# A change to a kernel

A Trainium2 kernel in raw Bass. Each change is traced through the code before it is run; then its result is given, and at the end why.

## The kernel

This version passes the check below. Parts that the changes do not touch are left out, as marked.

~~~python
from contextlib import ExitStack
import concourse.bass as bass
from concourse import mybir
P = 128
F32 = mybir.dt.float32
F32R = mybir.dt.float32r
ALU = mybir.AluOpType
ACT = mybir.ActivationFunctionType
AX = mybir.AxisListType
EPS = 1e-5
def flamingo_gated_block(
    nc: bass.Bass,
    x: bass.AP,
    ctx_in: bass.AP,
    g_xattn: bass.AP,
    g_ffn: bass.AP,
    Wq: bass.AP,
    bq: bass.AP,
    Wkv: bass.AP,
    bkv: bass.AP,
    Wo: bass.AP,
    bo: bass.AP,
# ... lines 23 to 29 left out
):
    B, L, D = x.shape
    M, C = ctx_in.shape[1:]
    ROUNDS, _, E = Wg.shape
    F = W1.shape[2]
    H = 16
    DH = D // H
    SCALE = float(DH) ** -0.5
    HQ = 32 // DH
    NQ = P // 32
    VW = DH + 2
    HS = 3
    PT = -(-H * M // P)
    N = B * L
    CH = 512
    NC = N // CH
    TC = CH // P
    NF = F // P
    BG = B // TC
    STEPS = ROUNDS * NC
    HM = HQ * M
    GATE_OPS = 11
    assert L == P and D == P and H == HQ * NQ and N % CH == 0 and F == NF * P and B % TC == 0
    tiles = [min(P, H * M - P * c) for c in range(PT)]
    head0 = [min(P * c // M, H - HS) for c in range(PT)]
    assert all((P * c + n - 1) // M < h + HS for c, (n, h) in enumerate(zip(tiles, head0)))
    TG = [(0, 4), (4, 8), (8, PT)]
    PVS = [(0, 3), (3, 6), (6, 8), (8, PT)]
    assert M <= P and C <= P and TC * M <= CH and F == CH and NF == 4 and STEPS == B
    with ExitStack() as stack:
        def sb(name, shape, dt=F32):
            return stack.enter_context(nc.sbuf_tensor(name, shape, dt))
        def sem(name):
            return stack.enter_context(nc.semaphore(name))
        ps = stack.enter_context(nc.psum_tensor("ps", [P, 8, CH], F32))
        ident = sb("ident", [P, P])
        head_at = sb("head_at", [P, NQ, HQ])
        head_mask = sb("head_mask", [P, HQ])
        before = sb("before", [P, E, E])
        after = sb("after", [P, E, E])
# ... lines 70 to 72 left out
        NCOL = E * NF + E + 2
# ... lines 74 to 102 left out
        xn = sb("xn", [P, B, D])
# ... lines 104 to 108 left out
        k_hi = sb("k_hi", [P, 2, HQ * M], F32R)
        k_lo = sb("k_lo", [P, 2, HQ * M], F32R)
        row_head = sb("row_head", [P, PT, H])
        v_st = sb("v_st", [P, 2, PT, HS * VW])
        shifted = sb("shifted", [P, NQ, HM])
        prob = sb("prob", [P, H * M])
        probT = sb("probT", [P, PT, L])
        mx = sb("mx", [P, H])
        rden = sb("rden", [P, H])
        o_n = sb("o_n", [P, D])
        oT_sb = sb("oT_sb", [P, L])
        cur = sb("cur", [P, N])
        xnT = cur
        lga = sb("lga", [P, TC, E])
        lg = sb("lg", [P, TC, E])
        beat_ge = sb("beat_ge", [P, TC, E, E])
        beat_gt = sb("beat_gt", [P, TC, E, E])
# ... lines 126 to 129 left out
        th = sb("th", [P, TC, E])
        wgt = sb("wgt", [P, TC, E])
        cw = sb("cw", [P, TC, E])
        out_sb = xn
        attention = ExitStack()
        def early(name, shape, dt=F32):
            return attention.enter_context(nc.sbuf_tensor(name, shape, dt))
        pick_f = early("pick_f", [M, H + 1, M])
        pick = early("pick", [M, (H + 1) * M], F32R)
        vaug = early("vaug", [M, B, H, VW])
        v_hi = early("v_hi", [M, B, H, VW], F32R)
        v_lo = early("v_lo", [M, B, H, VW], F32R)
        v_blk = early("v_blk", [P, PT, B, HS * VW])
        ctx_sb = early("ctx_sb", [M, B, C])
        ctxT = early("ctxT", [C, B * M])
        attention.close()
        contrib = sb("contrib", [P, 2, CH])
        cwb_sb = sb("cwb_sb", [P, 2, CH])
        x_lo = sb("x_lo", [P, CH], F32R)
# ... lines 149 to 163 left out
        cols_ready = sem("cols_ready")
        headmask_ready = sem("headmask_ready")
        tg_ready = sem("tg_ready")
        ones_ready = sem("ones_ready")
        bn_step = sem("bn_step")
        mv_ready = sem("mv_ready")
        veps_ready = sem("veps_ready")
# ... lines 171 to 177 left out
        v_stage = sem("v_stage")
        v_split = sem("v_split")
# ... lines 180 to 188 left out
        exp_done = sem("exp_done")
        pt_done = sem("pt_done")
        pt_moved = sem("pt_moved")
        pv_done = sem("pv_done")
        rden_done = sem("rden_done")
        on_done = sem("on_done")
        oT_done = sem("oT_done")
        oT_moved = sem("oT_moved")
        wo_done = sem("wo_done")
        x1_done = sem("x1_done")
        st_done = sem("st_done")
# ... lines 200 to 219 left out
        fin_done = sem("fin_done")
        SC = 0
        TB = 4
        OB = ps[:, 6, 0:H * VW]
        OT = ps[:, 7, 0:L]
        AO = ps[:, 7, L:L + D]
        YB = 4
        CWB = ps[:, 6, :]
        LG = ps[:, 7, 0:TC * ROUNDS * 2 * E]
        LG_N = ROUNDS * 2 * E
        WS = E * F // B
        J_W, J_CTX, J_K, J_V = 0, 1, 1 + BG, 1 + 2 * BG
        J_XN, J_Q = 1 + 3 * BG, 1 + 4 * BG
        J_VF = 1 + 5 * BG
        JOBS = J_VF + PT
        on_dve = [J_V <= j < J_XN or J_VF <= j for j in range(JOBS)]
        NG = len(TG)
        def moved(eng, j):
            n = sum(d == on_dve[j] for d in on_dve[:j + 1])
            eng.wait_ge(pre_dve if on_dve[j] else pre_act, n)
        def bank(j):
            return ps[:, j % 8, :]
        COLS = bank(J_CTX)[:, TC * M:TC * M + NCOL]
        x_v = x.rearrange("b l d -> l b d")
# ... lines 244 to 248 left out
        def _(sp):
            sp.dma_start(wq_in[:, :], Wq).then_inc(wproj_ld, 16)
            sp.dma_start(wk_in[:, :], kv_v[0].rearrange("h d c -> h d c")).then_inc(wproj_ld, 16)
            sp.dma_start(wv_in[:, :], kv_v[1].rearrange("h d c -> h d c")).then_inc(wproj_ld, 16)
            sp.dma_start(wo_in[:, :], Wo).then_inc(wproj_ld, 16)
            for c in range(BG):
                sp.dma_start(x_sb[:, TC * c:TC * c + TC, :],
                             x_v[:, TC * c:TC * c + TC, :]).then_inc(x_in[c], 16)
            sp.dma_start(wg_in[:, :, :], Wg.rearrange("r h e -> h r e")).then_inc(moe_ld, 16)
            sp.dma_start(w1_in[:, :].rearrange("h (e f) -> h e f", e=E),
                         W1.rearrange("e h f -> h e f")).then_inc(moe_ld, 16)
            sp.dma_start(w2_in[:, :].rearrange("p (e k h) -> p e k h", e=E, k=NF),
                         W2.rearrange("e (k p) h -> p e k h", p=P)).then_inc(moe_ld, 16)
            for c in range(NC):
                sp.wait_ge(fin_done, c + 1)
                sp.dma_start(out_v[:, TC * c:TC * c + TC, :],
                             out_sb[:, TC * c:TC * c + TC, :]).then_inc(out_st, 16)
            sp.wait_ge(out_st, 16 * NC)
        @block.gpsimd
        def _(pool):
# ... lines 269 to 296 left out
            def rstd_of(n):
                pool.wait_ge(mv_ready, B * n)
                nc.gpsimd.tensor_scalar(veps[:, :], mv[:, :, 1], EPS, None, ALU.add).then_inc(veps_ready, 1)
                pool.wait_ge(veps_ready, n)
                nc.gpsimd.tensor_tensor(rstd[:, :], veps[:, :], minus_half[:, :], ALU.pow).then_inc(rstd_ready, 1)
            rstd_of(1)
            headm = head_mask[:, :].unsqueeze(2).to_broadcast([P, HQ, M])
            def stage_k(b, s, first=False):
                if not first:
                    pool.wait_ge(scores_done, 2 * b - 2)
                pool.wait_ge(k_stage, 3 * b)
                kb = kT[:, bass.ds(b * M, M)].unsqueeze(1).to_broadcast([P, HQ, M])
                nc.gpsimd.tensor_tensor(k_f[:, :, :], kb, headm, ALU.mult).then_inc(k_stage, 1)
                nc.gpsimd.tensor_tensor(k_hi[:, s, :].rearrange("p (h m) -> p h m", m=M), kb, headm,
                                        ALU.mult).then_inc(k_stage, 1)
                pool.wait_ge(k_stage, 3 * b + 2)
                nc.gpsimd.tensor_tensor(k_lo[:, s, :], k_f[:, :, :].rearrange("p h m -> p (h m)"), k_hi[:, s, :].bitcast(F32),
                                        ALU.subtract).then_inc(k_stage, 1)
            def stage_v(b, s):
                pool.wait_ge(pv_done, NG * b)
                nc.gpsimd.tensor_copy(v_st[:, s, :, :], v_blk[:, :, bass.ds(b, 1), :]
                                      .rearrange("p c b v -> p c (b v)")).then_inc(v_stage, 1)
            def split_w(b):
                s = bass.ds(b * WS, WS)
                pool.wait_ge(w_hi, 2 * b + 2)
                nc.gpsimd.tensor_tensor(w1_lo[:, s], w1_in[:, s], w1_hi[:, s].bitcast(F32),
                                        ALU.subtract).then_inc(w_split, 1)
                nc.gpsimd.tensor_tensor(w2_lo[:, s], w2_in[:, s], w2_hi[:, s].bitcast(F32),
                                        ALU.subtract).then_inc(w_split, 1)
            pool.wait_ge(headmask_ready, 1)
            moved(pool, J_K + BG - 1)
            stage_k(0, 0, first=True)
# ... lines 329 to 331 left out
            nc.gpsimd.tensor_scalar(bo_row[:, :], bo_row[:, :], tgates[:, 0:1], None,
                                    ALU.mult).then_inc(xres_step, 1)
            pool.wait_ge(xres_step, 1)
            for c in range(BG):
                pool.wait_ge(x_in[c], 16)
            nc.gpsimd.tensor_tensor(xres[:, :, :], x_sb[:, :, :],
                                    bo_row[:, :].unsqueeze(1).to_broadcast([P, B, D]),
                                    ALU.add).then_inc(xres_step, 1)
            pool.wait_ge(moe_ld, 16 * 3)
            moved(pool, JOBS - 1)
            def stage(b, s, last=False):
                stage_v(b, s)
                split_w(b)
                if not last:
                    stage_k(b + 2, s)
# ... lines 347 to 354 left out
            UNITS = STEPS * E
# ... lines 356 to 363 left out
        def _(act):
# ... lines 365 to 408 left out
            def move_pt(b, g):
                first, end = TG[g]
                act.wait_ge(pt_done, NG * b + g + 1)
                act.wait_ge(pv_done, NG * b + g + 1)
                nc.scalar.activation(probT[:, first:end, :], ps[:, TB + g % 2, 0:(end - first) * L]
                                     .rearrange("p (c l) -> p c l", l=L), ACT.Copy).then_inc(pt_moved, 1)
            def move_oT(b):
                act.wait_ge(oT_done, b + 1)
                nc.scalar.activation(oT_sb[:, :], OT, ACT.Copy).then_inc(oT_moved, 1)
            def split_w(b):
                w = bass.ds(b * WS, WS)
                nc.scalar.activation(w1_hi[:, w], w1_in[:, w], ACT.Copy).then_inc(w_hi, 1)
                nc.scalar.activation(w2_hi[:, w], w2_in[:, w], ACT.Copy).then_inc(w_hi, 1)
            def exponentials(b, half, first=False):
                cols = slice(half * 2 * HM, (half + 1) * 2 * HM)
                act.wait_ge(sub_done, 2 * b + half + 1)
                if not first:
                    act.wait_ge(pt_done, NG * b)
                nc.scalar.activation(prob[:, cols], shifted[:, :, :].rearrange("p q n -> p (q n)")[:, cols],
                                     ACT.Exp, scale=SCALE).then_inc(exp_done, 1)
            def stage_q(b, s, first=False):
                if not first:
                    act.wait_ge(scores_done, 2 * b - 2)
                for q in range(NQ):
                    rows = slice(32 * q, 32 * q + 32)
                    t = nc.scalar.activation(q_hi[rows, s, q, :], qT[rows, bass.ds(b * L, L)], ACT.Copy)
                t.then_inc(q_hi_done, 1)
            def attend(b, s, first=False, scores=True, queries=True):
                if queries:
                    stage_q(b + 2, s)
                split_w(b)
                for g in range(NG):
                    move_pt(b, g)
                if not first:
                    move_oT(b - 1)
                if scores:
                    exponentials(b + 1, 0)
                    exponentials(b + 1, 1)
            moved(act, J_Q + BG - 1)
            act.wait_ge(q_zero, 2)
            stage_q(0, 0, first=True)
            stage_q(1, 1, first=True)
            act.wait_ge(moe_ld, 16 * 3)
            exponentials(0, 0, first=True)
            exponentials(0, 1, first=True)
            attend(0, 0, first=True)
            attend(1, 1)
            with act.Fori(1, B // 2 - 1) as j:
                attend(2 * j, 0)
                attend(2 * j + 1, 1)
            attend(B - 2, 0, queries=False)
            attend(B - 1, 1, scores=False, queries=False)
            move_oT(B - 1)
            for c in range(NC):
                act.wait_ge(curT_done, c + 1)
                nc.scalar.activation(cur[:, CH * c:CH * (c + 1)], ps[:, 4 + c, :], ACT.Copy).then_inc(cur_ready, TC)
            def gelu(n, e, k):
                act.wait_ge(w1_done, n + 1)
                act.wait_ge(lo_done, n + 1)
                nc.scalar.activation(g_sb[:, k, :], ps[:, k, :], ACT.Gelu_apprx_tanh,
                                     bias=b1_c[:, e * NF + k:e * NF + k + 1]).then_inc(gelu_done, 1)
            def high(n, u, e, k):
                act.wait_ge(gelu_done, n + NF + 1)
                act.wait_ge(y_done, u + 1)
                nc.scalar.activation(h_hi[:, e % 2, k, :], g_sb[:, k, :], ACT.Copy).then_inc(hi_act, 1)
            def hidden(u, e, gate=None):
                n = u * NF
                gelu(n, e, 0)
                gelu(n + 1, e, 1)
                high(n + 1, u, e, 1)
                if gate is not None:
                    act.wait_ge(gate_step, GATE_OPS * (gate + 1))
                    nc.scalar.activation(th[:, :, :], half_d[:, :, :], ACT.Tanh).then_inc(th_done, 1)
                gelu(n + 2, e, 2)
                gelu(n + 3, e, 3)
                high(n + 3, u, e, 3)
            def move_cwb(u, e):
                act.wait_ge(cwb_done, u + 1)
                act.wait_ge(y_read, u + 1)
                nc.scalar.activation(cwb_sb[:, e % 2, :], CWB, ACT.Copy).then_inc(cwb_moved, 1)
# ... lines 489 to 500 left out
        def _(dve):
            dve.sem_inc(lo_done, NF)
            dve.sem_inc(y_read, 2)
            nc.vector.memset(vaug[:, :, :, DH:VW], 1.0).then_inc(ones_ready, 1)
            nc.vector.memset(v_blk[:, PT - 1, :, :], 0.0).then_inc(ones_ready, 1)
            def aggregate():
                for b in range(B):
                    last = nc.vector.bn_aggr(mv[:, b, :], stats[:, b, :])
                    last.then_inc(mv_ready, 1)
            def normalise(src, n):
                dve.wait_ge(rstd_ready, n)
                for b in range(B):
                    nc.vector.tensor_scalar(xn[:, b, :], src[:, b, :], mv[:, b, 0:1], rstd[:, b:b + 1],
                                            ALU.subtract, ALU.mult).then_inc(xn_ready, 1)
            nc.vector.memset(q_hi[:, :, :, :].bitcast(F32), 0.0).then_inc(q_zero, 1)
            nc.vector.memset(q_lo[:, :, :, :].bitcast(F32), 0.0).then_inc(q_zero, 1)
            def stage_q(b, s):
                dve.wait_ge(q_hi_done, b + 1)
                for q in range(NQ):
                    rows = slice(32 * q, 32 * q + 32)
                    t = nc.vector.tensor_tensor(q_lo[rows, s, q, :], qT[rows, bass.ds(b * L, L)],
                                                q_hi[rows, s, q, :].bitcast(F32), ALU.subtract)
                t.then_inc(q_lo_done, 1)
# ... lines 524 to 530 left out
            nc.vector.tensor_reduce(head_mask[:, :], head_at[:, :, :].rearrange("p q h -> p h q"), AX.X,
                                    ALU.add).then_inc(headmask_ready, 1)
            dve.wait_ge(small_ld, 16 * 3)
            normalise(x_sb, 1)
            for c in range(BG):
                dve.wait_ge(pre_mm, J_V + c + 1)
                nc.vector.tensor_tensor(
                    vaug[:, TC * c:TC * (c + 1), :, 0:DH],
                    bank(J_V + c)[0:M, :].rearrange("m (b h d) -> m b h d", b=TC, h=H),
                    bv_row[0:M, :].rearrange("m (h d) -> m h d", h=H).unsqueeze(1).to_broadcast([M, TC, H, DH]),
                    ALU.add).then_inc(pre_dve, 1)
            dve.wait_ge(ones_ready, 2)
            dve.wait_ge(pre_dve, BG)
            nc.vector.tensor_copy(v_hi[:, :, :, :], vaug[:, :, :, :]).then_inc(v_split, 1)
            dve.wait_ge(v_split, 1)
            nc.vector.tensor_tensor(v_lo[:, :, :, :], vaug[:, :, :, :], v_hi[:, :, :, :].bitcast(F32),
                                    ALU.subtract).then_inc(v_split, 1)
            for c in range(PT):
                n, h = tiles[c], head0[c]
                dve.wait_ge(pre_mm, J_VF + c + 1)
                nc.vector.tensor_tensor(
                    v_blk[0:n, c, :, :].rearrange("p b (h v) -> p b h v", v=VW),
                    bank(J_VF + c)[0:n, 0:B * HS * VW].rearrange("p (b h v) -> p b h v", b=B, v=VW),
                    row_head[0:n, c, h:h + HS].unsqueeze(1).unsqueeze(3).to_broadcast([n, B, HS, VW]),
                    ALU.mult).then_inc(pre_dve, 1)
            moved(dve, J_Q + BG - 1)
            dve.wait_ge(q_zero, 2)
# ... lines 558 to 562 left out
            nc.vector.tensor_tensor(wg_s[:, :, 1, :], wg_in[:, :, :], wg_s[:, :, 0, :].bitcast(F32),
                                    ALU.subtract).then_inc(wg_split, 1)
            mx_v = mx[:, :].rearrange("p (q h) -> p q h", q=NQ)
            o_v = OB.rearrange("p (h v) -> p h v", v=VW)
            def shift(b, half, first=False):
                two = slice(2 * half, 2 * half + 2)
                scores = ps[:, SC + 2 * half:SC + 2 * half + 2, 0:HM].rearrange("p q (h m) -> p q h m", m=M)
                dve.wait_ge(scores_done, 2 * b + half + 1)
                nc.vector.tensor_reduce(mx_v[:, two, :], scores, AX.X, ALU.max).then_inc(mx_done, 1)
                dve.wait_ge(mx_done, 2 * b + half + 1)
                if not first:
                    dve.wait_ge(exp_done, 2 * b + half - 1)
                nc.vector.tensor_tensor(shifted[:, two, :].rearrange("p q (h m) -> p q h m", m=M), scores,
                                        mx_v[:, two, :].unsqueeze(3).to_broadcast([P, 2, HQ, M]),
                                        ALU.subtract).then_inc(sub_done, 1)
            def normalise_o(b):
                dve.wait_ge(pv_done, NG * b + 2 * NG)
                nc.vector.reciprocal(rden[:, :], o_v[:, :, DH]).then_inc(rden_done, 1)
                dve.wait_ge(rden_done, b + 1)
                nc.vector.tensor_tensor(o_n[:, :].rearrange("p (h d) -> p h d", h=H), o_v[:, :, 0:DH],
                                        rden[:, :].unsqueeze(2).to_broadcast([P, H, DH]),
                                        ALU.mult).then_inc(on_done, 1)
            def add_residual(b):
                row = bass.ds(b * D, D)
                dve.wait_ge(wo_done, b + 1)
                nc.vector.scalar_tensor_tensor(out=x1_sb[:, :, :].rearrange("p b d -> p (b d)")[:, row], in0=AO,
                                               scalar=tgates[:, 0:1],
                                               in1=xres[:, :, :].rearrange("p b d -> p (b d)")[:, row],
                                               op0=ALU.mult, op1=ALU.add).then_inc(x1_done, 1)
            def attend(b, s, scores=True, queries=True, values=True, residual=True):
                if scores:
                    shift(b + 1, 0)
                if values:
                    normalise_o(b - 1)
                if scores:
                    shift(b + 1, 1)
                if queries:
                    stage_q(b + 2, s)
                if residual:
                    add_residual(b - 2)
# ... lines 603 to 610 left out
                attend(2 * j + 1, 1)
            attend(B - 2, 0, queries=False)
            attend(B - 1, 1, scores=False, queries=False)
            attend(B, 0, scores=False, queries=False)
            add_residual(B - 1)
            dve.wait_ge(x1_done, B)
            for b in range(B):
                nc.vector.bn_stats(stats[:, b, :], x1_sb[:, b, :]).then_inc(bn_step, 1)
# ... lines 619 to 622 left out
            def split_x(i):
                cc = cur[:, bass.ds((i % NC) * CH, CH)]
                dve.wait_ge(cur_ready, TC * i + TC)
                dve.wait_ge(w1_done, E * NF * i)
                nc.vector.tensor_copy(x_hi[:, :], cc).then_inc(x_hi_done, 1)
                dve.wait_ge(x_hi_done, i + 1)
                nc.vector.tensor_tensor(x_lo[:, :], cc, x_hi[:, :].bitcast(F32), ALU.subtract).then_inc(x_split, 1)
            def lo(n, e, k):
                nc.vector.tensor_tensor(h_lo[:, e % 2, k, :], g_sb[:, k, :],
                                        h_hi[:, e % 2, k, :].bitcast(F32), ALU.subtract).then_inc(lo_done, 1)
            def split_hidden(u, e, pair):
                k = 2 * pair
                n = u * NF + k
                dve.wait_ge(gelu_done, n + NF + 1)
                dve.wait_ge(y_done, u + 1)
                nc.vector.tensor_copy(h_hi[:, e % 2, k, :], g_sb[:, k, :]).then_inc(hi_dve, 1)
                dve.wait_ge(hi_dve, 2 * u + pair + 1)
                lo(n, e, k)
                dve.wait_ge(hi_act, 2 * u + pair + 1)
                lo(n + 1, e, k + 1)
            def share(u, e):
                dve.wait_ge(y_done, u + 3)
                dve.wait_ge(cwb_moved, u + 2)
                dve.wait_ge(cur_ready, B + u - 1)
                nc.vector.scalar_tensor_tensor(out=contrib[:, e % 2, :], in0=ps[:, YB + e % 2, :],
                                               scalar=b2_c[:, e:e + 1], in1=cwb_sb[:, e % 2, :],
                                               op0=ALU.add, op1=ALU.mult).then_inc(y_read, 1)
            def router(i):
                t = [GATE_OPS * i]
                def step(ins):
                    t[0] = t[0] + 1
                    ins.then_inc(gate_step, 1)
                def settle():
                    dve.wait_ge(gate_step, t[0])
# ... lines 657 to 687 left out
            def weights(i):
                dve.wait_ge(th_done, i + 1)
                nc.vector.tensor_scalar(wgt[:, :, :], th[:, :, :], 0.5, 0.5, ALU.mult,
                                        ALU.add).then_inc(wgt_done, 1)
                dve.wait_ge(wgt_done, i + 1)
                dve.wait_ge(cwb_moved, E * i + 1)
                nc.vector.scalar_tensor_tensor(out=cw[:, :, :], in0=rank[:, :, :], scalar=2.0,
                                               in1=wgt[:, :, :], op0=ALU.is_lt, op1=ALU.mult).then_inc(cw_ready, 1)
            def unit(i, e, last=False):
                u = i * E + e
                if e == E - 1 and not last:
                    router(i + 1)
                if not (last and e == E - 1):
                    split_hidden(u + 1, (e + 1) % E, 0)
                    if e == E - 2 and not last:
                        split_x(i + 1)
                    split_hidden(u + 1, (e + 1) % E, 1)
                if e == E - 1 and not last:
                    weights(i + 1)
                share(u, e)
# ... lines 708 to 724 left out
        def _(pe):
# ... lines 726 to 766 left out
            for c in range(BG):
                j = J_Q + c
                moved(pe, j - 8)
                moved(pe, J_XN + c)
                mm(bank(j), wT[:, 0, :], xnT[:, CH * c:CH * (c + 1)], start=True, stop=True).then_inc(pre_mm, 1)
            pe.wait_ge(v_split, 2)
            pe.wait_ge(pick_ready, 1)
            for c in range(PT):
                j = J_VF + c
                n, h = tiles[c], slice(head0[c], head0[c] + HS)
                moved(pe, j - 8)
                for m, v in enumerate((v_hi, v_lo)):
                    t = mm(bank(j)[0:n, 0:B * HS * VW].rearrange("p (b x) -> p b x", b=B), pick[:, P * c:P * c + n],
                           v[:, :, h, :].rearrange("m b h v -> m b (h v)"), start=m == 0, stop=m == 1)
                t.then_inc(pre_mm, 1)
            def scores(b, s, q, first=False):
                if q == 0:
                    pe.wait_ge(q_lo_done, b + 1)
                    pe.wait_ge(k_stage, 3 * b + 3)
                if q % 2 == 0 and not first:
                    pe.wait_ge(sub_done, 2 * b - 1 + q // 2)
                passes = ((q_hi, k_hi), (q_hi, k_lo), (q_lo, k_hi))
                for n, (qs, ks) in enumerate(passes):
                    t = mm(ps[:, SC + q, 0:HM], qs[:, s, q, :], ks[:, s, :], start=n == 0, stop=n == len(passes) - 1)
                if q % 2 == 1:
                    t.then_inc(scores_done, 1)
            def transpose_probs(b, g):
                pe.wait_ge(exp_done, 2 * b + (1 if TG[g][1] * P <= 2 * HM else 2))
                pe.wait_ge(pt_moved, NG * b + NG + (1 if g == 2 else 0))
                for k, c in enumerate(range(*TG[g])):
                    t = tr(ps[0:tiles[c], TB + g % 2, k * L:(k + 1) * L], prob[:, P * c:P * c + tiles[c]], ident[:, :])
                t.then_inc(pt_done, 1)
            def weigh_values(b, s, first, end):
                if first == 0:
                    pe.wait_ge(v_stage, b + 1)
                    pe.wait_ge(on_done, b)
                for c in range(first, end):
                    for g, tg in enumerate(TG):
                        if c == tg[0]:
                            pe.wait_ge(pt_moved, NG * b + g + NG + 1)
                    n, h = tiles[c], head0[c]
                    t = mm(OB[:, h * VW:(h + HS) * VW], probT[0:n, c, :], v_st[0:n, s, c, :],
                           start=c == 0, stop=c == PT - 1, skip_group_check=True)
                    if any(c == tg[1] - 1 for tg in TG):
                        t.then_inc(pv_done, 1)
            def transpose_o(b, first=False):
                pe.wait_ge(on_done, b + 1)
                if not first:
                    pe.wait_ge(x1_done, b)
                tr(OT, o_n[:, :], ident[:, :]).then_inc(oT_done, 1)
            def project_o(b):
                pe.wait_ge(oT_moved, b + 1)
                mm(AO, oT_sb[:, :], wT[:, 3, :], start=True, stop=True).then_inc(wo_done, 1)
            def attend(b, s, logits=True, values=True, project=True, probs=True):
                for q in range(NQ):
                    if logits:
                        scores(b + 1, 1 - s, q)
                    if q == 1 and project:
                        project_o(b - 2)
                    if values:
                        weigh_values(b - 1, 1 - s, *PVS[q])
                if probs:
                    for g in range(NG):
                        transpose_probs(b, g)
                if values:
                    transpose_o(b - 1, first=not project)
            moved(pe, JOBS - 1)
            for q in range(NQ):
                scores(0, 0, q, first=True)
# ... lines 836 to 840 left out
            attend(B - 2, 0)
            attend(B - 1, 1, logits=False)
            attend(B, 0, logits=False, probs=False)
            project_o(B - 1)
            pe.wait_ge(x1_done, B)
            for b in range(B):
                pe.wait_ge(xn_ready, B + b + 1)
# ... lines 848 to 850 left out
            def logits(i):
                pe.wait_ge(x_split, i + 1)
                pe.wait_ge(gate_step, GATE_OPS * i)
                for t in range(TC):
                    o = LG[:, t * LG_N:(t + 1) * LG_N]
                    wg = wg_s[:, :, :, :].rearrange("p r s e -> p (r s e)")
                    mm(o, x_hi[:, t * P:(t + 1) * P], wg, start=True, stop=False)
                    m = mm(o, x_lo[:, t * P:(t + 1) * P], wg, start=False, stop=True)
                m.then_inc(logits_done, 1)
            def up(u, e):
                for k in range(NF):
                    n = u * NF + k
                    w = slice(e * F + k * P, e * F + (k + 1) * P)
                    pe.wait_ge(gelu_done, n + 1)
                    mm(ps[:, k, :], w1_hi[:, w], x_hi[:, :], start=True, stop=False)
                    mm(ps[:, k, :], w1_hi[:, w], x_lo[:, :], start=False, stop=False)
                    mm(ps[:, k, :], w1_lo[:, w], x_hi[:, :], start=False, stop=True).then_inc(w1_done, 1)
            def spread(u, i, e):
                if e == 0:
                    pe.wait_ge(cw_ready, i + 1)
                pe.wait_ge(cwb_moved, u + 1)
                for t in range(TC):
                    m = tr(CWB[:, t * P:(t + 1) * P], cw[:, t, e:e + 1].to_broadcast([P, P]), ident[:, :])
                m.then_inc(cwb_done, 1)
            def down(u, e):
                pe.wait_ge(y_read, u + 1)
                yb = ps[:, YB + e % 2, :]
                for k in range(NF):
                    w = slice((e * NF + k) * D, (e * NF + k + 1) * D)
                    pe.wait_ge(lo_done, u * NF + k + NF + 1)
                    hh, hl = h_hi[:, e % 2, k, :], h_lo[:, e % 2, k, :]
                    mm(yb, w2_hi[:, w], hh, start=k == 0, stop=False)
                    mm(yb, w2_hi[:, w], hl, start=False, stop=False)
                    m = mm(yb, w2_lo[:, w], hh, start=False, stop=k == NF - 1)
                m.then_inc(y_done, 1)
# ... lines 886 to 910 left out
_INS = ["x", "ctx_768", "g_xattn", "g_ffn", "L0_xattn_Wq", "L0_xattn_bq", "L0_xattn_Wkv", "L0_xattn_bkv",
        "L0_xattn_Wo", "L0_xattn_bo", "L0_ffn_Wg", "L0_ffn_bg", "L0_ffn_W1", "L0_ffn_b1", "L0_ffn_W2", "L0_ffn_b2"]
def kernel(**inputs):
# ... lines 914 to 919 left out
    for name in _INS:
        a = _np.ascontiguousarray(inputs[name])
        arrays[f"in_{name}_dram"] = a
        args.append(nc.dram_tensor(f"in_{name}_dram", a.shape, _mybir.dt.from_np(a.dtype), kind="ExternalInput").ap())
    x = inputs["x"]
    args.append(nc.dram_tensor("out_0_dram", x.shape, _mybir.dt.float32, kind="ExternalOutput").ap())
# ... lines 926 to 929 left out
~~~

## The check

Each version is built for the chip and then run in the instruction-level simulator with its race detector on. The run must end, and the outputs must be finite and agree with the reference within bounds. A version can fail by a data race, a semaphore race, a deadlock, NaN or inf, wrong values, a read of memory that it has not written, or a refusal by the build. The simulator fills memory that was never written with NaN and refuses most reads of bytes that still belong to an earlier tile.

## Change 1, to the kernel above

~~~diff
--- before.py
+++ after.py
@@ -37,9 +37,9 @@
     SCALE = float(DH) ** -0.5
     HQ = 32 // DH
     NQ = P // 32
-    VW = DH + 2
-    HS = 3
     PT = -(-H * M // P)
+    HS = 4
+    H2 = 2 * P // M
     N = B * L
     CH = 512
     NC = N // CH
@@ -51,8 +51,11 @@
     GATE_OPS = 11
     assert L == P and D == P and H == HQ * NQ and N % CH == 0 and F == NF * P and B % TC == 0
     tiles = [min(P, H * M - P * c) for c in range(PT)]
-    head0 = [min(P * c // M, H - HS) for c in range(PT)]
-    assert all((P * c + n - 1) // M < h + HS for c, (n, h) in enumerate(zip(tiles, head0)))
+    head0 = [H2 * (c // 2) + c % 2 for c in range(PT)]
+    heads = [min(HS, H - h) for h in head0]
+    assert PT % 2 == 0 and all(h <= P * c // M and (P * c + n - 1) // M < h + k
+                               for c, (n, h, k) in enumerate(zip(tiles, head0, heads)))
+    VS = 2 * P + H2 * DH
     TG = [(0, 4), (4, 8), (8, PT)]
     PVS = [(0, 3), (3, 6), (6, 8), (8, PT)]
     assert M <= P and C <= P and TC * M <= CH and F == CH and NF == 4 and STEPS == B
@@ -109,16 +112,30 @@
         k_hi = sb("k_hi", [P, 2, HQ * M], F32R)
         k_lo = sb("k_lo", [P, 2, HQ * M], F32R)
         row_head = sb("row_head", [P, PT, H])
-        v_st = sb("v_st", [P, 2, PT, HS * VW])
+        v_st = sb("v_st", [P, 2, (PT + 2) * P])
         shifted = sb("shifted", [P, NQ, HM])
         prob = sb("prob", [P, H * M])
         probT = sb("probT", [P, PT, L])
         mx = sb("mx", [P, H])
+        den = sb("den", [P, H])
         rden = sb("rden", [P, H])
-        o_n = sb("o_n", [P, D])
+        rT_sb = sb("rT_sb", [P, L])
         oT_sb = sb("oT_sb", [P, L])
         cur = sb("cur", [P, N])
         xnT = cur
+        out_sb = xn
+        attention = ExitStack()
+        def early(name, shape, dt=F32):
+            return attention.enter_context(nc.sbuf_tensor(name, shape, dt))
+        pick_f = early("pick_f", [M, H + 1, M])
+        pick = early("pick", [M, (H + 1) * M], F32R)
+        v_sb = early("v_sb", [M, B, H, DH])
+        v_hi = early("v_hi", [M, B, H, DH], F32R)
+        v_lo = early("v_lo", [M, B, H, DH], F32R)
+        v_blk = early("v_blk", [P, PT, B, HS * DH])
+        ctx_sb = early("ctx_sb", [M, B, C])
+        ctxT = early("ctxT", [C, B * M])
+        attention.close()
         lga = sb("lga", [P, TC, E])
         lg = sb("lg", [P, TC, E])
         beat_ge = sb("beat_ge", [P, TC, E, E])
@@ -130,19 +147,6 @@
         th = sb("th", [P, TC, E])
         wgt = sb("wgt", [P, TC, E])
         cw = sb("cw", [P, TC, E])
-        out_sb = xn
-        attention = ExitStack()
-        def early(name, shape, dt=F32):
-            return attention.enter_context(nc.sbuf_tensor(name, shape, dt))
-        pick_f = early("pick_f", [M, H + 1, M])
-        pick = early("pick", [M, (H + 1) * M], F32R)
-        vaug = early("vaug", [M, B, H, VW])
-        v_hi = early("v_hi", [M, B, H, VW], F32R)
-        v_lo = early("v_lo", [M, B, H, VW], F32R)
-        v_blk = early("v_blk", [P, PT, B, HS * VW])
-        ctx_sb = early("ctx_sb", [M, B, C])
-        ctxT = early("ctxT", [C, B * M])
-        attention.close()
         contrib = sb("contrib", [P, 2, CH])
         cwb_sb = sb("cwb_sb", [P, 2, CH])
         x_lo = sb("x_lo", [P, CH], F32R)
@@ -164,7 +168,7 @@
         cols_ready = sem("cols_ready")
         headmask_ready = sem("headmask_ready")
         tg_ready = sem("tg_ready")
-        ones_ready = sem("ones_ready")
+        fill_done = sem("fill_done")
         bn_step = sem("bn_step")
         mv_ready = sem("mv_ready")
         veps_ready = sem("veps_ready")
@@ -190,10 +194,11 @@
         pt_done = sem("pt_done")
         pt_moved = sem("pt_moved")
         pv_done = sem("pv_done")
+        den_done = sem("den_done")
         rden_done = sem("rden_done")
-        on_done = sem("on_done")
-        oT_done = sem("oT_done")
-        oT_moved = sem("oT_moved")
+        rT_done = sem("rT_done")
+        rT_moved = sem("rT_moved")
+        oT_ready = sem("oT_ready")
         wo_done = sem("wo_done")
         x1_done = sem("x1_done")
         st_done = sem("st_done")
@@ -220,8 +225,8 @@
         fin_done = sem("fin_done")
         SC = 0
         TB = 4
-        OB = ps[:, 6, 0:H * VW]
-        OT = ps[:, 7, 0:L]
+        OT = ps[:, 6, 0:L]
+        RT = ps[:, 7, 0:L]
         AO = ps[:, 7, L:L + D]
         YB = 4
         CWB = ps[:, 6, :]
@@ -237,6 +242,8 @@
         def moved(eng, j):
             n = sum(d == on_dve[j] for d in on_dve[:j + 1])
             eng.wait_ge(pre_dve if on_dve[j] else pre_act, n)
+        def slot(c):
+            return c % 2 * (PT // 2) + c // 2
         def bank(j):
             return ps[:, j % 8, :]
         COLS = bank(J_CTX)[:, TC * M:TC * M + NCOL]
@@ -314,8 +321,12 @@
                                         ALU.subtract).then_inc(k_stage, 1)
             def stage_v(b, s):
                 pool.wait_ge(pv_done, NG * b)
-                nc.gpsimd.tensor_copy(v_st[:, s, :, :], v_blk[:, :, bass.ds(b, 1), :]
-                                      .rearrange("p c b v -> p c (b v)")).then_inc(v_stage, 1)
+                for odd in range(2):
+                    at = odd * (P + DH)
+                    nc.gpsimd.tensor_copy(
+                        v_st[:, s, at:at + PT // 2 * VS].rearrange("p (c w) -> p c w", w=VS)[:, :, 0:HS * DH],
+                        v_blk[:, odd * (PT // 2):(odd + 1) * (PT // 2), bass.ds(b, 1), :]
+                        .rearrange("p c b v -> p c (b v)")).then_inc(v_stage, 1)
             def split_w(b):
                 s = bass.ds(b * WS, WS)
                 pool.wait_ge(w_hi, 2 * b + 2)
@@ -339,6 +350,7 @@
                                     ALU.add).then_inc(xres_step, 1)
             pool.wait_ge(moe_ld, 16 * 3)
             moved(pool, JOBS - 1)
+            pool.wait_ge(fill_done, 2)
             def stage(b, s, last=False):
                 stage_v(b, s)
                 split_w(b)
@@ -412,9 +424,10 @@
                 act.wait_ge(pv_done, NG * b + g + 1)
                 nc.scalar.activation(probT[:, first:end, :], ps[:, TB + g % 2, 0:(end - first) * L]
                                      .rearrange("p (c l) -> p c l", l=L), ACT.Copy).then_inc(pt_moved, 1)
-            def move_oT(b):
-                act.wait_ge(oT_done, b + 1)
-                nc.scalar.activation(oT_sb[:, :], OT, ACT.Copy).then_inc(oT_moved, 1)
+            def move_rT(b):
+                act.wait_ge(rT_done, b + 1)
+                act.wait_ge(oT_ready, b)
+                nc.scalar.activation(rT_sb[:, :], RT, ACT.Copy).then_inc(rT_moved, 1)
             def split_w(b):
                 w = bass.ds(b * WS, WS)
                 nc.scalar.activation(w1_hi[:, w], w1_in[:, w], ACT.Copy).then_inc(w_hi, 1)
@@ -424,6 +437,7 @@
                 act.wait_ge(sub_done, 2 * b + half + 1)
                 if not first:
                     act.wait_ge(pt_done, NG * b)
+                    act.wait_ge(den_done, b)
                 nc.scalar.activation(prob[:, cols], shifted[:, :, :].rearrange("p q n -> p (q n)")[:, cols],
                                      ACT.Exp, scale=SCALE).then_inc(exp_done, 1)
             def stage_q(b, s, first=False):
@@ -433,17 +447,16 @@
                     rows = slice(32 * q, 32 * q + 32)
                     t = nc.scalar.activation(q_hi[rows, s, q, :], qT[rows, bass.ds(b * L, L)], ACT.Copy)
                 t.then_inc(q_hi_done, 1)
-            def attend(b, s, first=False, scores=True, queries=True):
+            def attend(b, s, scores=True, queries=True):
                 if queries:
                     stage_q(b + 2, s)
                 split_w(b)
                 for g in range(NG):
                     move_pt(b, g)
-                if not first:
-                    move_oT(b - 1)
                 if scores:
                     exponentials(b + 1, 0)
                     exponentials(b + 1, 1)
+                move_rT(b)
             moved(act, J_Q + BG - 1)
             act.wait_ge(q_zero, 2)
             stage_q(0, 0, first=True)
@@ -451,14 +464,13 @@
             act.wait_ge(moe_ld, 16 * 3)
             exponentials(0, 0, first=True)
             exponentials(0, 1, first=True)
-            attend(0, 0, first=True)
+            attend(0, 0)
             attend(1, 1)
             with act.Fori(1, B // 2 - 1) as j:
                 attend(2 * j, 0)
                 attend(2 * j + 1, 1)
             attend(B - 2, 0, queries=False)
             attend(B - 1, 1, scores=False, queries=False)
-            move_oT(B - 1)
             for c in range(NC):
                 act.wait_ge(curT_done, c + 1)
                 nc.scalar.activation(cur[:, CH * c:CH * (c + 1)], ps[:, 4 + c, :], ACT.Copy).then_inc(cur_ready, TC)
@@ -501,8 +513,8 @@
         def _(dve):
             dve.sem_inc(lo_done, NF)
             dve.sem_inc(y_read, 2)
-            nc.vector.memset(vaug[:, :, :, DH:VW], 1.0).then_inc(ones_ready, 1)
-            nc.vector.memset(v_blk[:, PT - 1, :, :], 0.0).then_inc(ones_ready, 1)
+            nc.vector.memset(v_blk[:, PT - 1, :, :], 0.0).then_inc(fill_done, 1)
+            nc.vector.memset(v_st[:, :, :], 0.0).then_inc(fill_done, 1)
             def aggregate():
                 for b in range(B):
                     last = nc.vector.bn_aggr(mv[:, b, :], stats[:, b, :])
@@ -535,23 +547,23 @@
             for c in range(BG):
                 dve.wait_ge(pre_mm, J_V + c + 1)
                 nc.vector.tensor_tensor(
-                    vaug[:, TC * c:TC * (c + 1), :, 0:DH],
+                    v_sb[:, TC * c:TC * (c + 1), :, :],
                     bank(J_V + c)[0:M, :].rearrange("m (b h d) -> m b h d", b=TC, h=H),
                     bv_row[0:M, :].rearrange("m (h d) -> m h d", h=H).unsqueeze(1).to_broadcast([M, TC, H, DH]),
                     ALU.add).then_inc(pre_dve, 1)
-            dve.wait_ge(ones_ready, 2)
             dve.wait_ge(pre_dve, BG)
-            nc.vector.tensor_copy(v_hi[:, :, :, :], vaug[:, :, :, :]).then_inc(v_split, 1)
+            nc.vector.tensor_copy(v_hi[:, :, :, :], v_sb[:, :, :, :]).then_inc(v_split, 1)
             dve.wait_ge(v_split, 1)
-            nc.vector.tensor_tensor(v_lo[:, :, :, :], vaug[:, :, :, :], v_hi[:, :, :, :].bitcast(F32),
+            nc.vector.tensor_tensor(v_lo[:, :, :, :], v_sb[:, :, :, :], v_hi[:, :, :, :].bitcast(F32),
                                     ALU.subtract).then_inc(v_split, 1)
+            dve.wait_ge(fill_done, 1)
             for c in range(PT):
-                n, h = tiles[c], head0[c]
+                n, h, k = tiles[c], head0[c], heads[c]
                 dve.wait_ge(pre_mm, J_VF + c + 1)
                 nc.vector.tensor_tensor(
-                    v_blk[0:n, c, :, :].rearrange("p b (h v) -> p b h v", v=VW),
-                    bank(J_VF + c)[0:n, 0:B * HS * VW].rearrange("p (b h v) -> p b h v", b=B, v=VW),
-                    row_head[0:n, c, h:h + HS].unsqueeze(1).unsqueeze(3).to_broadcast([n, B, HS, VW]),
+                    v_blk[0:n, slot(c), :, 0:k * DH].rearrange("p b (h v) -> p b h v", v=DH),
+                    bank(J_VF + c)[0:n, 0:B * k * DH].rearrange("p (b h v) -> p b h v", b=B, v=DH),
+                    row_head[0:n, c, h:h + k].unsqueeze(1).unsqueeze(3).to_broadcast([n, B, k, DH]),
                     ALU.mult).then_inc(pre_dve, 1)
             moved(dve, J_Q + BG - 1)
             dve.wait_ge(q_zero, 2)
@@ -563,7 +575,6 @@
             nc.vector.tensor_tensor(wg_s[:, :, 1, :], wg_in[:, :, :], wg_s[:, :, 0, :].bitcast(F32),
                                     ALU.subtract).then_inc(wg_split, 1)
             mx_v = mx[:, :].rearrange("p (q h) -> p q h", q=NQ)
-            o_v = OB.rearrange("p (h v) -> p h v", v=VW)
             def shift(b, half, first=False):
                 two = slice(2 * half, 2 * half + 2)
                 scores = ps[:, SC + 2 * half:SC + 2 * half + 2, 0:HM].rearrange("p q (h m) -> p q h m", m=M)
@@ -575,13 +586,18 @@
                 nc.vector.tensor_tensor(shifted[:, two, :].rearrange("p q (h m) -> p q h m", m=M), scores,
                                         mx_v[:, two, :].unsqueeze(3).to_broadcast([P, 2, HQ, M]),
                                         ALU.subtract).then_inc(sub_done, 1)
+            def denominators(b):
+                dve.wait_ge(exp_done, 2 * b + 2)
+                nc.vector.tensor_reduce(den[:, :], prob[:, :].rearrange("p (h m) -> p h m", m=M), AX.X,
+                                        ALU.add).then_inc(den_done, 1)
+                dve.wait_ge(den_done, b + 1)
+                dve.wait_ge(rT_done, b)
+                nc.vector.reciprocal(rden[:, :], den[:, :]).then_inc(rden_done, 1)
             def normalise_o(b):
                 dve.wait_ge(pv_done, NG * b + 2 * NG)
-                nc.vector.reciprocal(rden[:, :], o_v[:, :, DH]).then_inc(rden_done, 1)
-                dve.wait_ge(rden_done, b + 1)
-                nc.vector.tensor_tensor(o_n[:, :].rearrange("p (h d) -> p h d", h=H), o_v[:, :, 0:DH],
-                                        rden[:, :].unsqueeze(2).to_broadcast([P, H, DH]),
-                                        ALU.mult).then_inc(on_done, 1)
+                dve.wait_ge(rT_moved, b + 1)
+                dve.wait_ge(wo_done, b)
+                nc.vector.tensor_tensor(oT_sb[:, :], OT, rT_sb[:, :], ALU.mult).then_inc(oT_ready, 1)
             def add_residual(b):
                 row = bass.ds(b * D, D)
                 dve.wait_ge(wo_done, b + 1)
@@ -589,13 +605,15 @@
                                                scalar=tgates[:, 0:1],
                                                in1=xres[:, :, :].rearrange("p b d -> p (b d)")[:, row],
                                                op0=ALU.mult, op1=ALU.add).then_inc(x1_done, 1)
-            def attend(b, s, scores=True, queries=True, values=True, residual=True):
+            def attend(b, s, scores=True, queries=True, values=True, residual=True, sums=True):
                 if scores:
                     shift(b + 1, 0)
+                if sums:
+                    denominators(b)
+                if scores:
+                    shift(b + 1, 1)
                 if values:
                     normalise_o(b - 1)
-                if scores:
-                    shift(b + 1, 1)
                 if queries:
                     stage_q(b + 2, s)
                 if residual:
@@ -611,7 +629,7 @@
                 attend(2 * j + 1, 1)
             attend(B - 2, 0, queries=False)
             attend(B - 1, 1, scores=False, queries=False)
-            attend(B, 0, scores=False, queries=False)
+            attend(B, 0, scores=False, queries=False, sums=False)
             add_residual(B - 1)
             dve.wait_ge(x1_done, B)
             for b in range(B):
@@ -773,10 +791,10 @@
             pe.wait_ge(pick_ready, 1)
             for c in range(PT):
                 j = J_VF + c
-                n, h = tiles[c], slice(head0[c], head0[c] + HS)
+                n, h = tiles[c], slice(head0[c], head0[c] + heads[c])
                 moved(pe, j - 8)
                 for m, v in enumerate((v_hi, v_lo)):
-                    t = mm(bank(j)[0:n, 0:B * HS * VW].rearrange("p (b x) -> p b x", b=B), pick[:, P * c:P * c + n],
+                    t = mm(bank(j)[0:n, 0:B * heads[c] * DH].rearrange("p (b x) -> p b x", b=B), pick[:, P * c:P * c + n],
                            v[:, :, h, :].rearrange("m b h v -> m b (h v)"), start=m == 0, stop=m == 1)
                 t.then_inc(pre_mm, 1)
             def scores(b, s, q, first=False):
@@ -798,38 +816,38 @@
                 t.then_inc(pt_done, 1)
             def weigh_values(b, s, first, end):
                 if first == 0:
-                    pe.wait_ge(v_stage, b + 1)
-                    pe.wait_ge(on_done, b)
+                    pe.wait_ge(v_stage, 2 * b + 2)
+                    pe.wait_ge(oT_ready, b)
                 for c in range(first, end):
                     for g, tg in enumerate(TG):
                         if c == tg[0]:
                             pe.wait_ge(pt_moved, NG * b + g + NG + 1)
-                    n, h = tiles[c], head0[c]
-                    t = mm(OB[:, h * VW:(h + HS) * VW], probT[0:n, c, :], v_st[0:n, s, c, :],
-                           start=c == 0, stop=c == PT - 1, skip_group_check=True)
+                    n = tiles[c]
+                    t = mm(OT, v_st[0:n, s, c * P:(c + 1) * P], probT[0:n, c, :], start=c == 0, stop=c == PT - 1)
                     if any(c == tg[1] - 1 for tg in TG):
                         t.then_inc(pv_done, 1)
-            def transpose_o(b, first=False):
-                pe.wait_ge(on_done, b + 1)
+            def transpose_rden(b, first=False):
+                pe.wait_ge(rden_done, b + 1)
                 if not first:
-                    pe.wait_ge(x1_done, b)
-                tr(OT, o_n[:, :], ident[:, :]).then_inc(oT_done, 1)
-            def project_o(b):
-                pe.wait_ge(oT_moved, b + 1)
+                    pe.wait_ge(x1_done, b - 1)
+                    pe.wait_ge(rT_moved, b)
+                tr(RT, rden[:, :].unsqueeze(2).to_broadcast([P, H, DH]), ident[:, :]).then_inc(rT_done, 1)
+            def project_o(b, last=False):
+                pe.wait_ge(oT_ready, b + 1)
+                pe.wait_ge(rT_moved, b + (1 if last else 2))
                 mm(AO, oT_sb[:, :], wT[:, 3, :], start=True, stop=True).then_inc(wo_done, 1)
             def attend(b, s, logits=True, values=True, project=True, probs=True):
                 for q in range(NQ):
                     if logits:
                         scores(b + 1, 1 - s, q)
-                    if q == 1 and project:
+                    if q == 2 and project:
                         project_o(b - 2)
                     if values:
                         weigh_values(b - 1, 1 - s, *PVS[q])
                 if probs:
                     for g in range(NG):
                         transpose_probs(b, g)
-                if values:
-                    transpose_o(b - 1, first=not project)
+                    transpose_rden(b, first=not project)
             moved(pe, JOBS - 1)
             for q in range(NQ):
                 scores(0, 0, q, first=True)
@@ -841,7 +859,7 @@
             attend(B - 2, 0)
             attend(B - 1, 1, logits=False)
             attend(B, 0, logits=False, probs=False)
-            project_o(B - 1)
+            project_o(B - 1, last=True)
             pe.wait_ge(x1_done, B)
             for b in range(B):
                 pe.wait_ge(xn_ready, B + b + 1)
~~~

### Trace

1. Hunks in order.
 - Constants: `HS = 4`, `H2`, `VS`, new `head0`/`heads`; `VW` is gone.
 - SBUF: `v_st` becomes `[P, 2, (PT + 2) * P]`; `den` and `rT_sb` arrive, `o_n` leaves; the `early` stack moves before `lga`; `vaug` becomes `v_sb`.
 - Semaphores: `fill_done`, `den_done`, `rT_done`, `rT_moved` and `oT_ready` replace `ones_ready`, `on_done`, `oT_done` and `oT_moved`.
 - PSUM: `OT` is in bank 6, `RT` and `AO` in bank 7.
 - Pool: `stage_v` makes two copies, and before the first `stage` Pool waits for `fill_done` 2.
 - ACT: `move_rT` ends `attend`; `exponentials` adds a `den_done` wait.
 - DVE: memsets, the V build, `denominators`, `normalise_o`, and the order inside `attend`.
 - PE: V jobs, `weigh_values`, `transpose_rden`, `project_o` at q == 2, and a tail call `project_o(B - 1, last=True)`.

2. Sizes. D = 128 and H = 16 give DH = 8, HQ = 4, NQ = 4, TC = 4. The input shapes are not printed. `TG` and the even-PT assert need PT = 10, which M = 77 fits; B = 16 fits `NC` banks from 4 and 16*4*8 = 512 columns. With M = 77, H2 = 3 and `head0` = 0,1,3,4,6,7,9,10,12,13, with `heads` 4 everywhere but 3 for c = 9. Tile 5 covers heads 8 to 9 inside 7..10; tile 7 covers 11 to 13 inside 10..13; tile 9 covers 14 to 15 inside 13..15. The assert holds.

3. Does the strided `v_st` layout land each head at its own column? VS = 256 + 24 = 280. Even c = 2i must start at 256i + 24i = 280i. Odd c must start at 128(2i+1) + 8(3i+1) = 280i + 136, and `at` = P + DH = 136. The odd slice ends at 136 + 1400 = 1536 = 12 * 128, exactly the buffer. Tile 8 writes 1120..1151, ending at its block edge. Tile 9 writes 1256..1287; the last 8 columns fall outside block 9, and nothing reads them.

4. Does any matmul read unwritten `v_st` or `v_blk`? `memset(v_st)` covers both slots before `pool.wait_ge(fill_done, 2)`. `slot(9)` = 5 + 4 = 9 = PT - 1, the slot the other memset zeroes, so rows 80..127 and columns 24..31 are zero. Other slots are filled fully by n = 128, k = 4. `fill_done` 1 precedes the DVE overwrite.

5. V jobs: the output is 16*32 = 512 fp32, one bank and at most 512 columns. `moved(pe, j - 8)` guards bank reuse. The moving view `h v` is contiguous. `v_stage` now rises 2 per b and the wait is `2 * b + 2`, which matches.

6. Space. `v_st` grows from 2400 to 12288 bytes, while the early group falls from 73512 to roughly 68648 if C = 128. Many allocations are left out, so no total can be formed. Moving `early` adds only the `lga`..`cw` group to its overlays; the printed ones are router-time buffers, touched after `cur_ready`, when attention is over.

7. Arithmetic. `OT` = v_st.T @ probT is [D, L]. `rden` broadcast over DH and transposed gives `RT` [D, L]. Their product feeds `project_o` as `oT_sb`. The DVE multiply takes one PSUM input (`OT`) and one SBUF input. The values agree with the old route.

8. `prob` now has a second reader. `denominators(b)` waits for `exp_done` 2b+2, and `exponentials(b+1)` waits for `den_done` b+1. `den_done` b+1 needs only exp b, so there is no cycle. `rden` is rewritten only after `rT_done` b.

9. Is bank 7 ordered on middle trips? Take b = 5. `transpose_rden(5)` waits `x1_done` 4, so `add_residual(3)` has finished reading `AO`, and `rT_moved` 5. `project_o(4)` in the next `attend` waits `rT_moved` 6, so ACT has left the bank. `add_residual(4)` ends before `transpose_rden(6)` through `x1_done` 5. Overwriting `AO` is thus protected by the `transpose_rden` standing between two projections.

10. First trips. `transpose_rden(1, first=True)`, if lines 836-840 call it with project off, lacks the `rT_moved` wait. Can it overwrite `RT` under `move_rT(0)`? `transpose_probs(1, 2)` before it waits `pt_moved` 3+3+1 = 7, reached by `move_pt(1, 0)`. That follows `move_rT(0)` on ACT, whose queue is strict FIFO per the Trainium skill's PSUM page. This one is closed.

11. Deadlock on a middle trip: `normalise_o(b-1)` waits `wo_done` b-1, which `project_o(b-2)` gives at q == 2 of PE `attend(b)`. That needs `oT_ready` b-1 from the previous DVE trip and `rT_moved` b from the previous ACT trip. Then `add_residual(b-2)` gives `x1_done` b-1 for `transpose_rden(b)`. It makes progress.

12. Last trip, B = 16. The removed `transpose_o(15)` carried `x1_done` 15 before the old `project_o(15)`. What stands there now? PE runs `attend(16, logits=False, probs=False)`: `project_o(14)` at q == 2 writes `AO` and raises `wo_done` to 15, then the remaining values run. `probs=False` skips `transpose_rden`. Next comes `project_o(15, last=True)`, waiting only `oT_ready` 16 and `rT_moved` 16. `pe.wait_ge(x1_done, B)` comes after that matmul.

13. DVE in `attend(16)`: `normalise_o(15)` raises `oT_ready` to 16, and after it `add_residual(14)` reads `AO` and raises `x1_done` to 15. So `oT_ready` 16 comes before that read. `rT_moved` 16 comes from `move_rT(15)` on ACT, which waits for `rT_done` 16 and `oT_ready` 15, neither of which implies `x1_done` 15. No wait orders the PE write of `AO` for b = 15 after the DVE read for b = 14. Same bytes, ps bank 7 columns 128..255, all quadrants.

14. Could timing hide it? Both start from the completion of `normalise_o(15)`: DVE goes straight to `add_residual(14)`, since `wo_done` 15 is already met, while PE is released by the same increment. The accesses overlap or at best stay unordered. The Trainium skill's PSUM page also counts a TensorE write with a VectorE read of one bank and quadrant as a collision.

15. Weighing. Layout, fills, prob reuse and the loop interior all close. The tail loses the `x1_done` wait on every schedule, while space stays uncertain. The forecast is a race on `AO` between `project_o(B - 1)` and `add_residual(B - 2)`.

Verdict before the run: it fails with a data race (chance of passing: 7 in 100).

### Result

The version was refused by the build.

~~~text
AssertionError: matmul: the stationary operand (lhsT) lowers to [[16, 128], [1, 16], [0, 8]], which must be a [K, M] pattern with exactly one free dimension (got 3 dims including the partition dim); slice or rearrange lhsT so its free dims merge (the compiler back end: "RHS AP can only have one free dimension")
  line 742, in flamingo_gated_block: @block.tensor
  line 854, in _: attend(0, 0, values=False, project=False)
  line 850, in attend: transpose_rden(b, first=not project)
  line 834, in transpose_rden: tr(RT, rden[:, :].unsqueeze(2).to_broadcast([P, H, DH]), ident[:, :]).then_inc(rT_done, 1)
~~~

## Trying a fix

The message rejects the lhsT of `tr(RT, ...)` in `transpose_rden`, reached from `attend(0, 0, values=False, project=False)`. Its pattern holds 128 partitions of pitch 16, 16 heads of step 1 and 8 copies of step 0. Steps 1 and 0 cannot merge, so two free dimensions remain where one is allowed. The change introduced this broadcast; step 7 checked only its values. A repair must supply 128 contiguous reciprocals, while the [P, 1] broadcast in `spread` has one free dimension and may stay. Widening `rden` to [P, D] lets the existing reciprocal repeat each head DH times, under the same `rden_done` and `rT_done` waits. Steps 12 to 14 also show the tail overwriting `AO` before `add_residual(14)` has read it; `project_o(15, last=True)` needs `x1_done` 15.

~~~diff
--- before.py
+++ after.py
@@ -119,5 +119,5 @@
         mx = sb("mx", [P, H])
         den = sb("den", [P, H])
-        rden = sb("rden", [P, H])
+        rden = sb("rden", [P, D])
         rT_sb = sb("rT_sb", [P, L])
         oT_sb = sb("oT_sb", [P, L])
@@ -593,5 +593,6 @@
                 dve.wait_ge(den_done, b + 1)
                 dve.wait_ge(rT_done, b)
-                nc.vector.reciprocal(rden[:, :], den[:, :]).then_inc(rden_done, 1)
+                nc.vector.reciprocal(rden[:, :].rearrange("p (h d) -> p h d", h=H),
+                                     den[:, :].unsqueeze(2).to_broadcast([P, H, DH])).then_inc(rden_done, 1)
             def normalise_o(b):
                 dve.wait_ge(pv_done, NG * b + 2 * NG)
@@ -832,8 +833,10 @@
                     pe.wait_ge(x1_done, b - 1)
                     pe.wait_ge(rT_moved, b)
-                tr(RT, rden[:, :].unsqueeze(2).to_broadcast([P, H, DH]), ident[:, :]).then_inc(rT_done, 1)
+                tr(RT, rden[:, :], ident[:, :]).then_inc(rT_done, 1)
             def project_o(b, last=False):
                 pe.wait_ge(oT_ready, b + 1)
                 pe.wait_ge(rT_moved, b + (1 if last else 2))
+                if last:
+                    pe.wait_ge(x1_done, b)
                 mm(AO, oT_sb[:, :], wT[:, 3, :], start=True, stop=True).then_inc(wo_done, 1)
             def attend(b, s, logits=True, values=True, project=True, probs=True):
~~~

The transpose now reads 128 contiguous columns, one free dimension, with unchanged values. The tail wait is met by `add_residual(14)`, which needs only `wo_done` 15 from the earlier `project_o(14)`, so it closes the `AO` race without a cycle. `rden` grows by 448 bytes per partition, and the SBUF total cannot be formed from the printed lines. Overlays in left-out lines are the other risk. A pass is more likely than not. Chance of passing: 77 in 100.

The patched version passed the check.

The run confirms that the patched version builds and ends correctly in the simulator; it was not run on a chip. The `rden` lines cure the refused operand and give up 448 bytes per partition. The try's "must supply 128 contiguous reciprocals" is stricter than the message, which asks only for one free dimension: the step-0 broadcast in `spread` is not contiguous and was built. No run tested the `x1_done` wait alone, so the tail race stays argued, not shown. The forecast's "needs only `wo_done` 15" omits the queue: `normalise_o(15)` precedes `add_residual(14)`, and its waits are met before `project_o(15, last=True)`.

## Why change 1 failed

The rule that decides is the builder's: outside DoubleRow, a stationary operand must have exactly one free dimension once its free dims have merged. It comes from the message, and no printed line of the kernel states it. Before the change `transpose_o` kept it by passing `o_n[:, :]`, already plain `[P, D]`.

A second rule concerns the tail: a PE write of `AO` has to wait for the DVE read of the previous `AO`. The `x1_done` wait in `transpose_o(B - 1)` used to give that order before the last projection. No run reached the tail without its replacement.

On a chip. The build refuses this version, so no program exists and nothing reaches a chip.

The trace in hindsight. Step 7 missed the fault at "`rden` broadcast over DH and transposed gives `RT` [D, L]". The values are right, but the step never wrote out the access pattern of the TensorE operand, which the printed shapes give.

Steps 12 and 13 found the missing order between `project_o(B - 1, last=True)` and `add_residual(B - 2)`. Step 15 ranked that race first, although a refusal by the build comes before any simulation.

Step 8's "`den_done` b+1 needs only exp b" leaves out the DVE queue: `shift(b + 1, 0)` runs before `denominators(b)` and waits for scores of b + 1. Those scores do not wait for `den_done` b+1, so there is still no cycle.

The space that step 6 left uncertain did suffice: the patched version, with a wider `rden`, was built.

To carry over. When a change feeds a broadcast view to a TensorE transpose or as a matmul's stationary operand, write out its [step, count] list and check that the free dims merge into one; a step-1 dim followed by a step-0 dim, both with counts above 1, does not.
